# Agent attention, token mixing and routed experts on one core

A Trainium2 kernel in raw Bass, and a series of changes to it. Each change is traced through the code, then its result is given.

The kernel runs in phases, among them agent_attention, token_mixer, experts and combine, each of which gives every engine it uses its own instruction list and orders the lists with counting semaphores. In agent_attention, `pipelined` walks 16 pairs of batches, and each compute engine runs a fixed list of functions whose first number is how many turns the function lags. The tensor engine writes PSUM banks, the scalar and vector engines copy them to SBUF, GpSimd masks the values, and the vector engine's `add` puts each result into `resid`. In experts, `in_turns` walks blocks of 256 rows through transposed input, gate and up products, a split into two fp16 halves, and the outer product. Buffers and banks there are reused every second or fourth block, and each reuse waits for the count that marks the earlier read.

## The inputs

The reference program's inputs, by name, type and shape:

~~~text
x: float32 [32, 16, 32, 128]
L0_conv_coalition: int32 [16]
L0_conv_masks: int32 [5, 16, 16]
L0_conv_agent_temporal_mask: int32 [32, 32]
L0_conv_emb_W: float32 [16, 128]
L0_conv_Wq: float32 [128, 128]
L0_conv_bq: float32 [128]
L0_conv_Wk: float32 [128, 128]
L0_conv_bk: float32 [128]
L0_conv_Wv: float32 [128, 128]
L0_conv_bv: float32 [128]
L0_conv_Wo: float32 [128, 128]
L0_conv_bo: float32 [128]
L1_attn_Wq: float32 [128, 128]
L1_attn_bq: float32 [128]
L1_attn_Wk: float32 [128, 128]
L1_attn_bk: float32 [128]
L1_attn_Wv: float32 [128, 128]
L1_attn_bv: float32 [128]
L1_ffn_router_w: float32 [128, 8]
L1_ffn_router_b: float32 [8]
L1_ffn_gate_up_proj: float32 [8, 128, 512]
L1_ffn_gate_up_proj_bias: float32 [8, 512]
L1_ffn_down_proj: float32 [8, 256, 128]
L1_ffn_down_proj_bias: float32 [8, 128]
~~~

## The kernel

This version passes the check below. Parts that the changes do not touch are left out, as marked.

~~~python
from contextlib import ExitStack
import numpy as np
import concourse.bass as bass
from concourse import mybir
F32, F16, BF16, I32 = mybir.dt.float32, mybir.dt.float16, mybir.dt.bfloat16, mybir.dt.int32
ALU = mybir.AluOpType
ACT = mybir.ActivationFunctionType
AX = mybir.AxisListType
P = 128
B, A, T, C = 32, 16, 32, 128
H, HD = 8, 16
S = 5
TILES = A * T // P
TOK = A * T
PAIRS = B // 2
GROUP = 4
WS = 64.0
GN_EPS, LN_EPS, ATT_EPS = 1e-5, 1e-5, 1e-6
TABLE_STEP = 18
E, I = 8, 256
BLOCK = 256
REGION = B * TOK + BLOCK
BLOCKS = 2 * B * TOK // BLOCK + E
TURN = 8
TURNS = BLOCKS // TURN
NOW = TURN + 2
ROW = C + 4
LN_STEPS, ROUTE_STEPS, PLACE_STEPS = 7, 22, 15
NO_SLOT = 1e6
HALF = 64
CONST = {}
def _constants():
# ... lines 33 to 45 left out
    put(0, "eye_qk", np.tile(np.eye(A), (S, 1)))
# ... lines 47 to 49 left out
    put(1, "rank_of", np.tile(float(E) - np.arange(E), (P, 8)))
    put(1, "region", np.tile(np.arange(E) * float(REGION), (P, 8)))
    put(1, "block_no", np.tile(np.arange(BLOCKS) * 1.0, (P, 1)))
# ... lines 53 to 55 left out
EARLY, LATE = _constants()
class Named(dict):
    def __getattr__(self, name):
        return self[name]
# ... lines 60 to 62 left out
def need(eng, sem, count):
    if isinstance(count, int) and count <= 0:
        return
    eng.wait_ge(sem, count)
def most(count, top):
    return min(count, top) if isinstance(count, int) else count
def pipelined(eng, steps, depth, unroll, work):
    def body(m, n):
        for together in work:
            running = []
            for stage, f, *args in together if isinstance(together, list) else [together]:
                if not isinstance(m, int) or 0 <= m - stage < steps:
                    running.append(f(m - stage, (n - stage) % unroll, *args) or iter(()))
            while running:
                for one in running[:2]:
                    if next(one, "end") == "end":
                        running.remove(one)
    for m in range(depth):
        body(m, m)
    with eng.Fori(0, (steps - depth) // unroll) as turn:
        for n in range(depth, depth + unroll):
            body(unroll * turn + n, n)
    for m in range(steps, steps + depth - 1):
        body(m, m)
def agent_attention(nc, cst, resid, ones16, x, coalition, masks, emb_W, Wq, bq, Wk, bk, Wv, bv, Wo, bo, consts):
    with ExitStack() as ctx:
        def sb(name, shape, dt=F32):
            return ctx.enter_context(nc.sbuf_tensor(name, shape, dt))
        def sem(name):
            return ctx.enter_context(nc.semaphore(name))
# ... lines 93 to 97 left out
        bq_par = sb("bq_par", [P, 2])
        bk_pair = sb("bk_pair", [P, 4])
        bo_row = sb("bo_row", [1, C])
        brow = sb("brow", [1, C])
        bo_hl = sb("bo_hl", [64, TOK], F16)
        inv16 = sb("inv16", [64, P], F16)
        emb16 = sb("emb16", [A, C])
        embT = sb("embT", [P, A])
        coal = sb("coal", [A, 1], I32)
        shift = sb("shift", [P, B, A])
        gst6 = sb("gst6", [P, B, 6])
        gsum = sb("gsum", [P, 2, B])
        gmean = sb("gmean", [P, 2, B])
# ... lines 111 to 133 left out
        ps = ctx.enter_context(nc.psum_tensor("ps", [P, 8, TOK], F32))
        bank_xy, bank_q, bank_k, bank_vo, bank_s, bank_t, bank_d = (ps[:, n, :] for n in range(7))
        s = Named({n: sem(n) for n in """
            consts_in weights_in masks_in coal_in emb_in r0_in r1_in r2_in r3_in r4_in r5_in r6_in r7_in x0_in x1_in
            setup_v spread_done half_set setup_pe gT_psum gst_done gvar_done gsum_done gmean_psum rstd_done
            xT_psum xi_done q_psum k_psum v_psum q0_done q1_done km_done v32_done vm_done
            s_psum rmax_done sm_done e_done et_psum et_done d_psum recip_done w_psum pm_done
            o_psum o32_done ot_psum ot32_done y_psum x1_done""".split()})
        x_in = [s.x0_in, s.x1_in]
        r_in = [s.r0_in, s.r1_in, s.r2_in, s.r3_in, s.r4_in, s.r5_in, s.r6_in, s.r7_in]
        block = ctx.enter_context(nc.Block())
        @block.sync
        def _(sp):
            sp.dma_start(cst[:], consts).then_inc(s.consts_in, 16)
            sp.dma_start(coal[:], coalition.rearrange("(a o) -> a o", o=1)).then_inc(s.coal_in, 16)
            sp.dma_start(mraw[:], masks.rearrange("s q k -> (s q) k")).then_inc(s.masks_in, 16)
            for n, w in enumerate((Wq, Wk, Wv, Wo)):
                sp.dma_start(w_f[:, n, :], w).then_inc(s.weights_in, 16)
            for n, v in enumerate((bq, bk, bv)):
                sp.dma_start(bias0[:, n:n + 1], v.rearrange("(c o) -> c o", o=1)).then_inc(s.weights_in, 16)
            sp.dma_start(bo_row[:], bo.rearrange("(o c) -> o c", o=1)).then_inc(s.weights_in, 16)
            for g, loaded in enumerate(r_in):
                part = slice(GROUP * g, GROUP * (g + 1))
                sp.dma_start(resid[:, part, :], x_tok[part].rearrange("b p c -> p b c")).then_inc(loaded, 16)
            def second_pass(m):
                for u in range(2):
                    need(sp, s.xT_psum, 2 * m + u - 1)
                    sp.dma_start(xb[:, u, :], x_tok[2 * m + u]).then_inc(x_in[u], 16)
            second_pass(0)
            with sp.Fori(1, PAIRS) as m:
                second_pass(m)
        @block.gpsimd
        def _(pool):
            g = nc.gpsimd
            g.memset(half[:], -0.5).then_inc(s.half_set, 1)
            pool.wait_ge(s.coal_in, 16)
            g.indirect_dma_start(emb16[:], None, emb_W, bass.IndirectOffsetOnAxis(ap=coal[:], axis=0)).then_inc(s.emb_in, 16)
            pool.wait_ge(s.half_set, 1)
            pool.wait_ge(s.gvar_done, 1)
            g.tensor_tensor(rstd[:], gtmp[:, 1, :], half[:], ALU.pow).then_inc(s.rstd_done, 1)
            def values(k, ring, u):
                e, slot = 2 * k + u, 2 * ring + u
                need(pool, s.v32_done, e + 1)
                need(pool, s.o_psum, e - 1)
                full = v32[:, slot, :].rearrange("p (n d) -> p n d", d=HD)
                mask = pair_of[:, 0:1].rearrange("p (n d) -> p n d", d=1).to_broadcast([P, TILES * H, HD])
                g.tensor_tensor(vm[:, u, :, 0, :], full, mask, ALU.mult)
                for n in range(1, 4):
                    ins = g.tensor_scalar(vm[:, u, :, n, :], full, pair_of[:, n:n + 1], None, ALU.mult)
                ins.then_inc(s.vm_done, 1)
            pipelined(pool, PAIRS, 4, 3, [(2, values, 0), (2, values, 1)])
        @block.scalar
        def _(act):
            a = nc.scalar
            def exp(k, ring, u):
                c = 2 * k + u
                need(act, s.sm_done, c + 1)
                a.activation(sm[:, u, :], sm[:, u, :], ACT.Exp, scale=HD ** -0.5).then_inc(s.e_done, 1)
            def et(k, ring, u):
                c = 2 * k + u
                need(act, s.et_psum, c + 1)
                need(act, s.pm_done, c - 1)
                a.activation(pt[:, u, :], bank_t, ACT.Copy).then_inc(s.et_done, 1)
            def odd_queries(k, ring):
                need(act, s.q_psum, 2 * k + 2)
                need(act, s.s_psum, 2 * k)
                for r in range(2):
                    ins = a.activation(qm[:, 1, :, r, :], bank_q.rearrange("p (t a) -> p t a", a=A), ACT.Identity,
                                       bias=bq_par[:, r:r + 1], scale=parity[:, r:r + 1])
                ins.then_inc(s.q1_done, 1)
            def keys(k, ring, u):
                b = 2 * k + u
                need(act, s.k_psum, b + 1)
                need(act, s.s_psum, b - 1)
                for n in range(4):
                    ins = a.activation(km[:, u, :, n, :], bank_k.rearrange("p (t a) -> p t a", a=A), ACT.Identity,
                                       bias=bk_pair[:, n:n + 1], scale=pair_of[:, n:n + 1])
                ins.then_inc(s.km_done, 1)
            def v(k, ring, u):
                b, slot = 2 * k + u, 2 * ring + u
                need(act, s.v_psum, b + 1)
                need(act, s.vm_done, b - 5)
                a.activation(v32[:, slot, :], bank_vo, ACT.Copy).then_inc(s.v32_done, 1)
            def o(k, ring, u):
                e = 2 * k + u
                need(act, s.o_psum, e + 1)
                need(act, s.ot_psum, e - 1)
                a.activation(o32[:, u, :].rearrange("p (n h d) -> p h n d", n=4, h=H), bank_vo.rearrange("p (h n d) -> p h n d", n=4, h=H),
                             ACT.Copy, scale=1.0 / S).then_inc(s.o32_done, 1)
            def ot(k, ring, u):
                e = 2 * k + u
                need(act, s.ot_psum, e + 1)
                need(act, s.y_psum, e - 1)
                a.activation(ot32[:, u, :], bank_t, ACT.Copy).then_inc(s.ot32_done, 1)
            act.wait_ge(s.setup_v, TABLE_STEP)
            pipelined(act, PAIRS, 4, 3, [
                (1, exp, 0), (3, o, 0), (1, et, 0), (1, exp, 1), (0, keys, 0), (3, o, 1), (1, et, 1),
                (0, v, 0), (3, ot, 0), (0, odd_queries), (3, ot, 1), (0, keys, 1), (0, v, 1),
            ])
        @block.tensor
        def _(pe):
            t = nc.tensor
            def first(g):
                pe.wait_ge(r_in[g], 16)
# ... lines 238 to 243 left out
            first(0)
            pe.wait_ge(s.setup_v, 4)
            t.matmul(ps[:, 4, 0:S * A], mrep[:], ident[0:S * A, 0:S * A], start=True, stop=True).then_inc(s.setup_pe, 1)
            pe.wait_ge(s.emb_in, 16)
            t.transpose(ps[:, 5, 0:A], emb16[:], ident[0:A, 0:A]).then_inc(s.setup_pe, 1)
            pe.wait_ge(s.weights_in, 16 * 8)
            t.matmul(ps[0:1, 6, 0:C], bias0[:, 2:3], w_f[:, 3, :], start=True, stop=True).then_inc(s.setup_pe, 1)
            for g in range(1, B // GROUP):
                first(g)
            pe.wait_ge(s.setup_v, TABLE_STEP)
            pe.wait_ge(s.gst_done, B)
            for q in range(A):
                last = t.transpose(ps[0:HALF, q // 4, (q % 4) * P:(q % 4 + 1) * P], msum[:, q, :], ident)
            last.then_inc(s.setup_pe, 1)
            pe.wait_ge(s.gsum_done, 1)
            t.matmul(ps[:, 7, 0:2 * B], group, gsum[:].rearrange("p n b -> p (n b)"), start=True, stop=True).then_inc(s.gmean_psum, 1)
            pe.wait_ge(s.spread_done, 1)
            def xT(k, ring, u):
                b = 2 * k + u
                need(pe, x_in[u], 16 * k + 16)
                need(pe, s.xi_done, b)
                need(pe, s.x1_done, b - 6 - u)
                for j in range(TILES):
                    at = bank_xy[:, j * P:(j + 1) * P].rearrange("p (g a) -> p a g", a=A)
                    last = t.transpose(at, xb[:, u, j * P:(j + 1) * P], ident)
                last.then_inc(s.xT_psum, 1)
            def qk(k, ring, u):
                c = 2 * k + u
                need(pe, s.q1_done if u else s.q0_done, k + 1)
                need(pe, s.km_done, c + 1)
                need(pe, s.sm_done, c)
                for n in range(T // TILES):
                    for j in range(TILES):
                        at = j * (T // TILES) + n
                        last = t.matmul(bank_s[32 * j:32 * j + 32, n * 64:(n + 1) * 64], qm[:, u, at].rearrange("p r a -> p (r a)"),
                                        km[:, u, at].rearrange("p n a -> p (n a)"), start=True, stop=True)
                last.then_inc(s.s_psum, 1)
            def q_k(k, ring, u):
                b = 2 * k + u
                need(pe, s.xi_done, b + 1)
                if u:
                    need(pe, s.q0_done, k + 1)
                else:
                    need(pe, s.q1_done, k)
                t.matmul(bank_q, w_f[:, 0, :], xi[:, u, :], start=True, stop=True).then_inc(s.q_psum, 1)
                need(pe, s.km_done, b)
                t.matmul(bank_k, w_f[:, 1, :], xi[:, u, :], start=True, stop=True).then_inc(s.k_psum, 1)
            def v(k, ring, u):
                b = 2 * k + u
                need(pe, s.xi_done, b + 1)
# ... lines 294 to 297 left out
                last.then_inc(s.v_psum, 1)
            def et(k, ring, u):
                c = 2 * k + u
                need(pe, s.e_done, c + 1)
# ... lines 302 to 305 left out
                    last = t.transpose(bank_t[:, n * P:(n + 1) * P], sm[:, u, n * P:(n + 1) * P], ident)
                last.then_inc(s.et_psum, 1)
            def sums(k, ring):
                need(pe, s.et_done, 2 * k + 2)
                need(pe, s.pm_done, 2 * k)
                e4 = pt[:].rearrange("p u (g q) -> p q u g", q=A)
                for n in range(A // 2):
                    for r in range(2):
                        q, lo = r * A // 2 + n, HALF * r
                        last = t.matmul(bank_d[lo:lo + HALF, n * 64:(n + 1) * 64], msum[:, q, :], e4[:, q], start=True, stop=True)
                last.then_inc(s.d_psum, 1)
            def weights(k, ring):
                need(pe, s.recip_done, k + 1)
                need(pe, s.pm_done, 2 * k)
                for n in range(A // 2):
                    for r in range(2):
                        lo = HALF * r
                        last = t.matmul(ps[:, 6 + r, n * 64:(n + 1) * 64], mspread[lo:lo + S * 8, n, :],
                                        recip[lo:lo + S * 8, n, :], start=True, stop=True)
                last.then_inc(s.w_psum, 1)
            def pv(k, ring, u):
                e = 2 * k + u
                need(pe, s.pm_done, e + 1)
                need(pe, s.vm_done, e + 1)
                if u:
# ... lines 331 to 333 left out
                for h in range(H):
                    for j in range(TILES):
                        n = (h // 2) * 8 + j * 2 + h % 2
                        last = t.matmul(bank_vo[32 * j:32 * j + 32, h * 64:(h + 1) * 64], pm[:, u, n].rearrange("p r a -> p (r a)"),
                                        vm[:, u, j * H + h].rearrange("p n d -> p (n d)"), start=True, stop=True)
                last.then_inc(s.o_psum, 1)
            def ot(k, ring, u):
                e = 2 * k + u
                need(pe, s.o32_done, e + 1)
# ... lines 343 to 345 left out
                for n in range(4):
                    at = bank_t.rearrange("p (j a n r) -> p n j r a", j=TILES, n=4, r=2)[:, n]
                    last = t.transpose(at, o32[:, u, n * P:(n + 1) * P], ident)
                last.then_inc(s.ot_psum, 1)
            def y(k, ring, u):
                e = 2 * k + u
                need(pe, s.ot32_done, e + 1)
                need(pe, s.x1_done, e)
                if u == 0:
                    need(pe, s.xi_done, most(e + 8, B))
                t.matmul(bank_xy, inv16[:], bo_hl[:], start=True, stop=False)
                for j in range(TILES):
                    last = t.matmul(bank_xy[:, j * P:(j + 1) * P], ot32[:, u, j * P:(j + 1) * P], w_f[:, 3, :], start=False, stop=j == TILES - 1)
                last.then_inc(s.y_psum, 1)
            pipelined(pe, PAIRS, 4, 3, [
                (1, qk, 0), (3, pv, 0), (0, xT, 0), (2, weights), (1, qk, 1), (0, xT, 1), (1, et, 0), (0, q_k, 0),
                (1, et, 1), (3, pv, 1), (3, ot, 0), (1, sums), (0, v, 0), (0, q_k, 1), (3, ot, 1), (3, y, 0),
                (0, v, 1), (3, y, 1),
            ])
        @block.vector
        def _(dve):
            v = nc.vector
            steps = [0]
            def step(ins):
                ins.then_inc(s.setup_v, 1)
                steps[0] += 1
                dve.wait_ge(s.setup_v, steps[0])
            dve.wait_ge(s.consts_in, 16)
            dve.wait_ge(s.masks_in, 16)
# ... lines 375 to 382 left out
            step(v.tensor_scalar(bk_pair[:], pair_of, bias0[:, 1:2], None, ALU.mult))
            dve.wait_ge(s.setup_pe, 1)
            step(v.tensor_copy(mkq[:].rearrange("p s q -> p (s q)"), ps[:, 4, 0:S * A]))
            for n in range(8):
# ... lines 387 to 389 left out
            assert steps[0] == TABLE_STEP
            dve.wait_ge(s.setup_pe, 2)
            step(v.tensor_copy(embT[:], ps[:, 5, 0:A]))
            dve.wait_ge(s.setup_pe, 3)
            step(v.tensor_tensor(brow[:], ps[0:1, 6, 0:C], bo_row[:], ALU.add))
            step(v.tensor_scalar(brow[:], brow[:], WS, None, ALU.mult))
# ... lines 396 to 401 left out
            for b in range(B):
                dve.wait_ge(s.gT_psum, b + 1)
                v.bn_stats(gst6[:, b, :], ps[:, b % 4, :]).then_inc(s.gst_done, 1)
            dve.wait_ge(s.gst_done, B)
            even, dev_even, odd, dev_odd = (gst6[:, :, n] for n in (1, 2, 4, 5))
# ... lines 407 to 411 left out
            v.tensor_tensor(gsum[:, 0, :], even, odd, ALU.add).then_inc(s.gsum_done, 1)
            dve.wait_ge(s.setup_pe, 4)
            for q4 in range(4):
                lo, n = HALF * (q4 // 2), 4 * (q4 % 2)
                ins = v.tensor_copy(mspread[lo:lo + HALF, n:n + 4, :], ps[0:HALF, q4, :].rearrange("p (n c) -> p n c", n=4))
            ins.then_inc(s.spread_done, 1)
            dve.wait_ge(s.spread_done, 1)
            dve.wait_ge(s.gmean_psum, 1)
            v.tensor_copy(gmean[:].rearrange("p n b -> p (n b)"), ps[:, 7, 0:2 * B]).then_inc(s.gst_done, 1)
            dve.wait_ge(s.gst_done, B + 1)
            step(v.tensor_tensor(gtmp[:, 0, :], gmean[:, 0, :], gmean[:, 0, :], ALU.mult))
            v.scalar_tensor_tensor(gtmp[:, 1, :], gmean[:, 1, :], GN_EPS, gtmp[:, 0, :], ALU.add, ALU.subtract).then_inc(s.gvar_done, 1)
            dve.wait_ge(s.rstd_done, 1)
            step(v.scalar_tensor_tensor(nmr[:], gmean[:, 0, :], -1.0, rstd[:], ALU.mult, ALU.mult))
            step(v.tensor_tensor(shift[:], embT[:].rearrange("p (o a) -> p o a", o=1).to_broadcast([P, B, A]),
                                 nmr[:].rearrange("p (b o) -> p b o", o=1).to_broadcast([P, B, A]), ALU.add))
            def xi_(k, ring, u):
                b = 2 * k + u
                need(dve, s.xT_psum, b + 1)
                need(dve, s.v_psum, b - 1)
                v.scalar_tensor_tensor(xi[:, u, :].rearrange("p (t a) -> p t a", a=A), bank_xy.rearrange("p (t a) -> p t a", a=A),
                                       rstd[:, bass.ds(b, 1)],
                                       shift[:, bass.ds(b, 1), :].to_broadcast([P, T, A]), ALU.mult, ALU.add).then_inc(s.xi_done, 1)
            def even_queries(k, ring):
                need(dve, s.q_psum, 2 * k + 1)
                need(dve, s.s_psum, 2 * k - 1)
                for r in range(2):
                    ins = v.tensor_scalar(qm[:, 0, :, r, :], bank_q.rearrange("p (t a) -> p t a", a=A), parity[:, r:r + 1],
                                          bq_par[:, r:r + 1], ALU.mult, ALU.add)
                ins.then_inc(s.q0_done, 1)
            def shifted(k, ring, u):
                c = 2 * k + u
                need(dve, s.s_psum, c + 1)
                s3 = bank_s.rearrange("p (g n k) -> p g n k", n=4, k=A)
                v.tensor_reduce(rmax[:, u, :], bank_s.rearrange("p (t k) -> p t k", k=A), AX.X, ALU.max).then_inc(s.rmax_done, 1)
                need(dve, s.rmax_done, c + 1)
                need(dve, s.et_psum, c - 1)
                v.tensor_tensor(sm[:, u, :].rearrange("p (n g k) -> p g n k", n=4, k=A), s3,
                                rmax[:, u, :].rearrange("p (g n o) -> p g n o", n=4, o=1).to_broadcast([P, T // 4, 4, A]), ALU.subtract).then_inc(s.sm_done, 1)
            def p(k, ring, u):
                need(dve, s.w_psum, k + 1)
# ... lines 453 to 455 left out
                for r in range(2):
                    ins = v.scalar_tensor_tensor(pm[:, u, :, r, :], e3, parity[:, r:r + 1], w, ALU.mult, ALU.mult)
                ins.then_inc(s.pm_done, 1)
            def reciprocals(k, ring):
                need(dve, s.d_psum, k + 1)
                need(dve, s.w_psum, k)
                v.reciprocal(recip[:].rearrange("p n g -> p (n g)"), bank_d).then_inc(s.recip_done, 1)
            def add(k, ring, u):
                e = 2 * k + u
                need(dve, s.y_psum, e + 1)
                r = resid[:, e, :]
                v.tensor_tensor(r, bank_xy, r, ALU.add).then_inc(s.x1_done, 1)
            for loaded in r_in:
                dve.wait_ge(loaded, 16)
            pipelined(dve, PAIRS, 4, 3, [
                (1, shifted, 0), (0, xi_, 0), (2, p, 0), (1, shifted, 1), (0, xi_, 1), (2, p, 1), (0, even_queries),
                (1, reciprocals), (3, add, 0), (3, add, 1),
            ])
def chain(eng, sem, base):
    done = [0]
    def step(ins, wait=True):
        ins.then_inc(sem, 1)
        done[0] += 1
        if wait:
            eng.wait_ge(sem, base + done[0])
    return step
def woven_chain(eng, sem, base):
    done = [0]
    def step(ins, wait=True):
        ins.then_inc(sem, 1)
        done[0] += 1
        count = base + done[0]
        yield
        if wait:
            eng.wait_ge(sem, count)
    return step
def token_mixer(nc, cst, resid, ones16, ident, late, ffn, rows_dram, Wq, bq, Wk, bk, Wv, bv, router_w, router_b,
# ... lines 493 to 495 left out
    with ExitStack() as ctx:
        def sb(name, shape, dt=F32):
            return ctx.enter_context(nc.sbuf_tensor(name, shape, dt))
# ... lines 499 to 535 left out
        ps = ctx.enter_context(nc.psum_tensor("m_ps", [P, 8, TOK], F32))
        bank_x, bank_q, banks_kv, bank_s, banks_o, bank_r = ps[:, 0], ps[:, 1], ps[:, 2:4], ps[:, 4], ps[:, 5:7], ps[:, 7]
        s = Named({n: ctx.enter_context(nc.semaphore("m_" + n)) for n in """
# ... lines 539 to 545 left out
        def _(sp):
            sp.dma_start(cst[:], late).then_inc(s.late_in, 16)
            sp.dma_start(wq[:], Wq).then_inc(s.small_in, 16)
            sp.dma_start(wkv[:, 0, :], Wk).then_inc(s.small_in, 16)
            sp.dma_start(wkv[:, 1, :], Wv).then_inc(s.small_in, 16)
            sp.dma_start(wr[:], router_w).then_inc(s.small_in, 16)
            sp.dma_start(bq_col[:], bq.rearrange("(c o) -> c o", o=1)).then_inc(s.small_in, 16)
            sp.dma_start(bkv_f[:, 0, :], bk.rearrange("(o c) -> o c", o=1)).then_inc(s.small_in, 16)
            sp.dma_start(bkv_f[:, 1, :], bv.rearrange("(o c) -> o c", o=1)).then_inc(s.small_in, 16)
            sp.dma_start(rb[:], router_b.rearrange("(o e) -> o e", o=1).to_broadcast([P, E])).then_inc(s.small_in, 16)
            sp.dma_start(w1_f[:], gate_up.rearrange("e c i -> c e i")).then_inc(s.w1_in, 16)
            sp.dma_start(w2_f[:], down.rearrange("e (n i) c -> i e n c", n=2)).then_inc(s.w2_in, 16)
            sp.dma_start(b1_f[:], gate_up_bias.rearrange("(o e) i -> o (e i)", o=1)).then_inc(s.b_in, 16)
            sp.dma_start(b2_f[:], down_bias.rearrange("(o e) c -> o (e c)", o=1)).then_inc(s.b_in, 16)
            sp.wait_ge(s.set_v, 10)
            sp.dma_start(rows_dram[E * REGION:E * REGION + BLOCK].rearrange("(n p) w -> p n w", p=P), ffn["nobody"][:]).then_inc(s.nobody_in, 16)
            sp.wait_ge(s.table, 2)
            for e in range(E):
                row = sp.value_load(ffn["tail_i"][0:1, e:e + 1], min_val=e * REGION, max_val=(e + 1) * REGION - BLOCK)
                sp.dma_start(rows_dram[bass.ds(row, BLOCK)].rearrange("(n p) w -> p n w", p=P), ffn["nobody"][:]).then_inc(s.nobody_in, 16)
            sp.wait_ge(s.nobody_in, 16 * (E + 1))
        @block.gpsimd
        def _(pool):
            g = nc.gpsimd
            g.memset(half[:], -0.5).then_inc(s.set_g, 1)
            g.memset(b1_hl[:], 0.0).then_inc(s.b_zero, 1)
            g.memset(b2_hl[:], 0.0).then_inc(s.b_zero, 1)
            pool.wait_ge(s.set_g, 1)
            def biases_low(k, ring):
                if not isinstance(k, int) or k != 2:
                    return
                pool.wait_ge(s.bh_done, 2)
                g.tensor_tensor(b1_f[:], b1_f[:], b1_row[0:1, :], ALU.subtract).then_inc(s.bl_done, 1)
                g.tensor_tensor(b2_f[:], b2_f[:], b2_row[0:1, :], ALU.subtract).then_inc(s.bl_done, 1)
            def power(k, ring, n, stat, steps, norm, pow_done):
                pool.wait_ge(stat, steps * (k + 1))
                need(pool, norm, 2 * k)
                g.tensor_tensor(stw[:, n, 5, :], stw[:, n, 4, :], half[:], ALU.pow).then_inc(pow_done, 1)
            def rows_ready(k, ring):
                pool.wait_ge(s.place_done, k + 1)
                pool.wait_ge(s.lo_done, 2 * k + 2)
                need(pool, s.rows_out, 16 * 16 * k)
            def send(k, ring, u):
                slot = 2 * ring + u
                for j in range(TILES):
                    for n in range(2):
                        g.indirect_dma_start(rows_dram, bass.IndirectOffsetOnAxis(ap=place[:, slot, j, n:n + 1], axis=0),
                                             rows[:, slot, j, :], None).then_inc(s.rows_out, 16)
            pipelined(pool, PAIRS, 6, 2, [
                (5, rows_ready), (3, power, 1, s.stat2, LN_STEPS, s.norm2, s.pow2),
                (0, power, 0, s.stat1, LN_STEPS, s.norm1, s.pow1), (0, biases_low), (5, send, 0), (5, send, 1),
            ])
            pool.wait_ge(s.rows_out, 16 * 16 * PAIRS)
# ... lines 599 to 635 left out
            def q(k, ring, u):
                b = 2 * k + u
                need(act, s.q_psum, b + 1)
                need(act, s.qf_done, b)
                a.activation(ef[:, 0, :], bank_q, ACT.Exp, bias=bq_col[:]).then_inc(s.qe_done, 1)
                a.activation(rf[:, 0, :], bank_q, ACT.Relu, bias=bq_col[:]).then_inc(s.qe_done, 1)
# ... lines 642 to 681 left out
            def q(k, ring, u):
                b = 2 * k + u
                need(pe, s.xt_done, b + 1)
                need(pe, s.qe_done, 2 * b)
                t.matmul(bank_q, wq[:], xt[:, u, :], start=True, stop=True).then_inc(s.q_psum, 1)
# ... lines 687 to 927 left out
META_STEPS = 4
def in_turns(eng, *stages, start=None):
    def turn(m, exists):
        if start:
            start(m)
        for p in range(TURN):
            for lag, f in stages:
                if exists(TURN * m + p - lag):
                    f(TURN * m + p - lag, (p - lag) % 4, (p - lag) % TURN)
    turn(0, lambda k: k >= 0)
    with eng.Fori(1, TURNS) as m:
        turn(m, lambda k: True)
    turn(TURNS, lambda k: k < BLOCKS)
def experts(nc, ident, ffn, rows_dram, res_dram):
    w1_hl, b1_hl, w2_hl, b2_hl = ffn["w1_hl"], ffn["b1_hl"], ffn["w2_hl"], ffn["b2_hl"]
    with ExitStack() as ctx:
        def sb(name, shape, dt=F32):
            return ctx.enter_context(nc.sbuf_tensor(name, shape, dt))
        ident16 = sb("e_ident16", [P, P], F16)
        ones16 = sb("e_ones16", [P, BLOCK], F16)
        xg = sb("e_xg", [P, 4, 2, ROW])
        xt = sb("e_xt", [P, 2, 2, BLOCK], F16)
        sig = sb("e_sig", [P, 2, 2 * BLOCK])
        gs = sb("e_gs", [P, 2, 2 * BLOCK])
        hid = sb("e_hid", [P, 2, 2 * BLOCK])
        hid_hl = sb("e_hid_hl", [P, 2, 2, 2, BLOCK], F16)
        first_choice = sb("e_first", [P, 2, 2])
        wt = sb("e_wt", [P, 4, 2])
        dest = sb("e_dest", [P, 4, 2], I32)
        y = sb("e_y", [P, 4, 2, C])
        one, held = sb("e_one", [1, 1]), sb("e_held", [1, 1])
        ps = ctx.enter_context(nc.psum_tensor("e_ps", [P, 8, 2 * BLOCK], F32))
        s = Named({n: ctx.enter_context(nc.semaphore("e_" + n)) for n in """
            set_v set_g held x0_in x1_in x2_in x3_in xT xt_done g_psum u_psum sig_done gs_done hid_done hh_done
            hl_done y_psum y_done meta r0_out r1_out r2_out r3_out""".split()})
        x_in = [s.x0_in, s.x1_in, s.x2_in, s.x3_in]
        r_out = [s.r0_out, s.r1_out, s.r2_out, s.r3_out]
        block = ctx.enter_context(nc.Block())
        @block.sync
        def _(sp):
            def load(m):
                for i in range(4):
                    row = sp.value_load(ffn["first_i"][0:1, bass.ds(4 * m + i, 1)], min_val=0, max_val=E * REGION)
                    need(sp, s.meta, META_STEPS * (4 * m + i - 3))
                    sp.dma_start(xg[:, i], rows_dram[bass.ds(row, BLOCK)].rearrange("(n p) w -> p n w", p=P)).then_inc(x_in[i], 16)
            load(0)
            with sp.Fori(1, BLOCKS // 4) as m:
                load(m)
        @block.gpsimd
        def _(pool):
            nc.gpsimd.memset(one[:], 0.0).then_inc(s.set_g, 1)
            pool.wait_ge(s.set_g, 1)
            def send(m):
                for i in range(4):
                    need(pool, s.held, 4 * m + i)
                    pool.wait_ge(s.y_done, 4 * m + i + 1)
                    nc.gpsimd.tensor_tensor(held[:], one[:], one[:], ALU.mult).then_inc(s.held, 1)
                    for n in range(2):
                        nc.gpsimd.indirect_dma_start(res_dram, bass.IndirectOffsetOnAxis(ap=dest[:, i, n:n + 1], axis=0),
                                                     y[:, i, n, :], None, bounds_check=2 * B * TOK - 1, oob_is_err=False).then_inc(r_out[i], 16)
            send(0)
            with pool.Fori(1, BLOCKS // 4) as m:
                send(m)
            for r in r_out:
                pool.wait_ge(r, 16 * 2 * BLOCKS // 4)
        @block.tensor
        def _(pe):
            t = nc.tensor
            pe.wait_ge(s.set_v, 2)
            now = []
            def look_up(m):
                word = pe.value_load(ffn["turn_i"][0:1, 0, bass.ds(m, 1)], min_val=0, max_val=E ** NOW - 1)
                now[:] = [(word // E ** n) % E for n in range(NOW)]
            def xT(k, i, j):
                pe.wait_ge(x_in[i], 4 * (k - i) + 16)
                need(pe, s.xt_done, k - 1)
                dst = ps[:, i % 2, 0:BLOCK].bitcast(F16).rearrange("p (l n c) -> p l n c", l=2, n=2)
                src = xg[:, i].bitcast(F16)
                for l in range(2):
                    for n in range(2):
                        last = t.transpose(dst[:, l, n], src[:, n, l * C:(l + 1) * C], ident16[:])
                last.then_inc(s.xT, 1)
            def inner(k, i, j):
                e = now[2 + (j + 1) % TURN]
                need(pe, s.xt_done, k + 1)
                x2 = [xt[:, i % 2, l, :] for l in range(2)]
                for bank, part, free, psum in ((2, 0, s.gs_done, s.g_psum), (4, 2, s.hid_done, s.u_psum)):
                    need(pe, free, k - 1)
                    for n in range(2):
                        at = (part + n) * P
                        o = ps[:, bank + i % 2, n * BLOCK:(n + 1) * BLOCK]
                        hi, lo = (w1_hl[:, bass.ds(e, 1), l, at:at + P].rearrange("p o c -> p (o c)") for l in range(2))
                        t.matmul(o, b1_hl[:, bass.ds(e, 1), at:at + P].rearrange("p o c -> p (o c)"), ones16[:], start=True, stop=False)
                        t.matmul(o, hi, x2[0], start=False, stop=False)
                        t.matmul(o, hi, x2[1], start=False, stop=False)
                        last = t.matmul(o, lo, x2[0], start=False, stop=True)
                    last.then_inc(psum, 1)
            def outer(k, i, j):
                e = now[(j + 3) % TURN]
                need(pe, s.hl_done, k + 1)
                need(pe, s.y_done, k - 1)
                for n in range(2):
                    o = ps[:, 6 + i % 2, n * C:(n + 1) * C]
                    t.matmul(o, ones16[:, 0:P], b2_hl[:, bass.ds(e, 1), :].rearrange("p o c -> p (o c)"), start=True, stop=False)
                    for q in range(2):
                        hi, lo = (hid_hl[:, i % 2, l, q, n * P:(n + 1) * P] for l in range(2))
                        whi, wlo = (w2_hl[:, bass.ds(e, 1), l, q, :].rearrange("p o c -> p (o c)") for l in range(2))
                        t.matmul(o, hi, whi, start=False, stop=False)
                        t.matmul(o, hi, wlo, start=False, stop=False)
                        last = t.matmul(o, lo, whi, start=False, stop=q == 1)
                last.then_inc(s.y_psum, 1)
            in_turns(pe, (0, xT), (1, inner), (3, outer), start=look_up)
        @block.scalar
        def _(act):
            a = nc.scalar
            def x(k, i, j):
                need(act, s.xT, k + 1)
                need(act, s.u_psum, k - 1)
                a.activation(xt[:, i % 2].rearrange("p l c -> p (l c)"), ps[:, i % 2, 0:BLOCK].bitcast(F16), ACT.Copy).then_inc(s.xt_done, 1)
            def sigmoid(k, i, j):
                need(act, s.g_psum, k + 1)
                need(act, s.gs_done, k - 1)
                a.activation(sig[:, i % 2], ps[:, 2 + i % 2], ACT.Sigmoid, scale=1.702 / WS).then_inc(s.sig_done, 1)
            def high(k, i, j):
                need(act, s.hid_done, k + 1)
                need(act, s.y_psum, k - 1)
                need(act, s.hl_done, k - 1)
                a.activation(hid_hl[:, i % 2, 0].rearrange("p q c -> p (q c)"), hid[:, i % 2], ACT.Copy).then_inc(s.hh_done, 1)
            def result(k, i, j):
                need(act, s.y_psum, k + 1)
                need(act, s.meta, META_STEPS * (k + 1))
                need(act, r_out[i], 8 * (k - i))
                for n in range(2):
                    ins = a.activation(y[:, i, n, :], ps[:, 6 + i % 2, n * C:(n + 1) * C], ACT.Copy, scale=wt[:, i, n:n + 1])
                ins.then_inc(s.y_done, 1)
            in_turns(act, (0, x), (2, high), (1, sigmoid), (4, result))
        @block.vector
        def _(dve):
            v = nc.vector
            step = chain(dve, s.set_v, 0)
            step(v.tensor_copy(ident16[:], ident))
            step(v.memset(ones16[:], 1.0))
            def meta(k, i, j):
                need(dve, x_in[i], 4 * (k - i) + 16)
                need(dve, s.xT, k + 1)
                need(dve, s.y_done, k - 3)
                need(dve, r_out[i], 8 * (k - i))
                step = chain(dve, s.meta, META_STEPS * k)
                word = lambda n: xg[:, i, :, C + n]
                one = first_choice[:, i % 2]
                step(v.tensor_scalar(one, word(2), ffn["expert"][:, bass.ds(k, 1)], None, ALU.is_equal))
                step(v.tensor_tensor(wt[:, i], one, word(1), ALU.mult), False)
                step(v.tensor_tensor(dest[:, i], word(3), one, ALU.subtract))
                step(v.tensor_tensor(wt[:, i], wt[:, i], word(0), ALU.add), False)
            def gated(k, i, j):
                need(dve, s.sig_done, k + 1)
                need(dve, s.hid_done, k - 1)
                v.scalar_tensor_tensor(gs[:, i % 2], ps[:, 2 + i % 2], 1.0 / (WS * WS), sig[:, i % 2], ALU.mult, ALU.mult).then_inc(s.gs_done, 1)
                need(dve, s.gs_done, k + 1)
                need(dve, s.u_psum, k + 1)
                need(dve, s.hl_done, k - 1)
                need(dve, s.hh_done, k - 1)
                v.scalar_tensor_tensor(hid[:, i % 2], ps[:, 4 + i % 2], WS, gs[:, i % 2], ALU.add, ALU.mult).then_inc(s.hid_done, 1)
            def low(k, i, j):
                need(dve, s.hh_done, k + 1)
                need(dve, s.y_psum, k - 1)
                v.tensor_tensor(hid_hl[:, i % 2, 1].rearrange("p q c -> p (q c)"), hid[:, i % 2],
                                hid_hl[:, i % 2, 0].rearrange("p q c -> p (q c)"), ALU.subtract).then_inc(s.hl_done, 1)
            in_turns(dve, (2, meta), (2, low), (1, gated))
def combine(nc, resid, res_dram, out):
    out_tok = out.rearrange("b a (tl j) c -> b (a tl) (j c)", j=TILES)
    res_tok = res_dram.rearrange("(b p j n) c -> b p (j n c)", p=P, j=TILES, n=2)
    with ExitStack() as ctx:
        yb = ctx.enter_context(nc.sbuf_tensor("c_y", [P, 4, 2 * TOK], F32))
        s = Named({n: ctx.enter_context(nc.semaphore("c_" + n)) for n in
# ... lines 1103 to 1106 left out
        def _(sp):
            def load(m):
                for i in range(4):
                    need(sp, s.both_done, 4 * m + i - 3)
                    sp.dma_start(yb[:, i, :], res_tok[4 * m + i]).then_inc(y_in[i], 16)
            load(0)
            with sp.Fori(1, B // 4) as m:
                load(m)
        @block.vector
        def _(dve):
            with dve.Fori(0, B // 4) as m:
                for i in range(4):
                    b = 4 * m + i
                    y4 = yb[:, i, :].rearrange("p (j n c) -> p j n c", j=TILES, n=2)
                    r = resid[:, b, :].rearrange("p (j c) -> p j c", j=TILES)
                    dve.wait_ge(y_in[i], 16 * m + 16)
                    nc.vector.tensor_tensor(r, r, y4[:, :, 0, :], ALU.add).then_inc(s.one_done, 1)
                    dve.wait_ge(s.one_done, b + 1)
                    nc.vector.tensor_tensor(r, r, y4[:, :, 1, :], ALU.add).then_inc(s.both_done, 1)
        @block.scalar
        def _(act):
            with act.Fori(0, B) as b:
                act.wait_ge(s.both_done, b + 1)
                act.dma_start(out_tok[b], resid[:, b, :]).then_inc(s.out_done, 16)
            act.wait_ge(s.out_done, 16 * B)
def build(nc, t):
    rows_dram = nc.dram_tensor("rows", (E * REGION + BLOCK, ROW), F32, kind="Internal").ap()
    res_dram = nc.dram_tensor("results", (2 * B * TOK, C), F32, kind="Internal").ap()
    with ExitStack() as ctx:
        def sb(name, shape, dt=F32):
            return ctx.enter_context(nc.sbuf_tensor(name, shape, dt))
# ... lines 1138 to 1157 left out
_INS = """x L0_conv_coalition L0_conv_masks L0_conv_emb_W L0_conv_Wq L0_conv_bq L0_conv_Wk L0_conv_bk L0_conv_Wv L0_conv_bv
    L0_conv_Wo L0_conv_bo L1_attn_Wq L1_attn_bq L1_attn_Wk L1_attn_bk L1_attn_Wv L1_attn_bv L1_ffn_router_w L1_ffn_router_b
    L1_ffn_gate_up_proj L1_ffn_gate_up_proj_bias L1_ffn_down_proj L1_ffn_down_proj_bias""".split()
def kernel(**inputs):
# ... lines 1162 to 1165 left out
    for name, a in [(n, inputs[n]) for n in _INS] + [("early", EARLY), ("late", LATE)]:
        a = np.ascontiguousarray(a)
        arrays[f"in_{name}"] = a
        tensors[name] = nc.dram_tensor(f"in_{name}", a.shape, mybir.dt.from_np(a.dtype), kind="ExternalInput").ap()
    tensors["out"] = nc.dram_tensor("out_0", (B, A, T, C), F32, kind="ExternalOutput").ap()
# ... lines 1171 to 1173 left out
~~~

## The check

Each version is built for the chip and then run in the instruction-level simulator with its race detector on. The run must end, and the outputs must be finite and agree with the reference within bounds. A version can fail by a data race (a PSUM bank conflict among them), a semaphore race, a deadlock, NaN or inf, wrong values, a read of memory that it has not written, or a refusal by the build. The simulator fills memory that was never written with NaN and refuses most reads of bytes that still belong to an earlier tile.

## Change 1, to the kernel above

~~~diff
--- before.py
+++ after.py
@@ -194,13 +194,12 @@
                 need(act, s.et_psum, c + 1)
                 need(act, s.pm_done, c - 1)
                 a.activation(pt[:, u, :], bank_t, ACT.Copy).then_inc(s.et_done, 1)
-            def odd_queries(k, ring):
-                need(act, s.q_psum, 2 * k + 2)
-                need(act, s.s_psum, 2 * k)
-                for r in range(2):
-                    ins = a.activation(qm[:, 1, :, r, :], bank_q.rearrange("p (t a) -> p t a", a=A), ACT.Identity,
-                                       bias=bq_par[:, r:r + 1], scale=parity[:, r:r + 1])
-                ins.then_inc(s.q1_done, 1)
+            def q(k, ring, u):
+                b = 2 * k + u
+                need(act, s.q_psum, b + 1)
+                need(act, s.s_psum, b - 1)
+                a.activation(qm[:, u, :, 1, :], bank_q.rearrange("p (t a) -> p t a", a=A), ACT.Identity,
+                             bias=bq_par[:, 1:2], scale=parity[:, 1:2]).then_inc(s.q1_done, 1)
             def keys(k, ring, u):
                 b = 2 * k + u
                 need(act, s.k_psum, b + 1)
@@ -227,8 +226,8 @@
                 a.activation(ot32[:, u, :], bank_t, ACT.Copy).then_inc(s.ot32_done, 1)
             act.wait_ge(s.setup_v, TABLE_STEP)
             pipelined(act, PAIRS, 4, 3, [
-                (1, exp, 0), (3, o, 0), (1, et, 0), (1, exp, 1), (0, keys, 0), (3, o, 1), (1, et, 1),
-                (0, v, 0), (3, ot, 0), (0, odd_queries), (3, ot, 1), (0, keys, 1), (0, v, 1),
+                (1, exp, 0), (3, o, 0), (1, et, 0), (1, exp, 1), (0, q, 0), (0, keys, 0), (3, o, 1), (1, et, 1),
+                (0, v, 0), (3, ot, 0), (0, q, 1), (3, ot, 1), (0, keys, 1), (0, v, 1),
             ])
         @block.tensor
         def _(pe):
@@ -269,7 +268,8 @@
                 last.then_inc(s.xT_psum, 1)
             def qk(k, ring, u):
                 c = 2 * k + u
-                need(pe, s.q1_done if u else s.q0_done, k + 1)
+                need(pe, s.q0_done, c + 1)
+                need(pe, s.q1_done, c + 1)
                 need(pe, s.km_done, c + 1)
                 need(pe, s.sm_done, c)
                 for n in range(T // TILES):
@@ -281,10 +281,8 @@
             def q_k(k, ring, u):
                 b = 2 * k + u
                 need(pe, s.xi_done, b + 1)
-                if u:
-                    need(pe, s.q0_done, k + 1)
-                else:
-                    need(pe, s.q1_done, k)
+                need(pe, s.q0_done, b)
+                need(pe, s.q1_done, b)
                 t.matmul(bank_q, w_f[:, 0, :], xi[:, u, :], start=True, stop=True).then_inc(s.q_psum, 1)
                 need(pe, s.km_done, b)
                 t.matmul(bank_k, w_f[:, 1, :], xi[:, u, :], start=True, stop=True).then_inc(s.k_psum, 1)
@@ -432,13 +430,12 @@
                 v.scalar_tensor_tensor(xi[:, u, :].rearrange("p (t a) -> p t a", a=A), bank_xy.rearrange("p (t a) -> p t a", a=A),
                                        rstd[:, bass.ds(b, 1)],
                                        shift[:, bass.ds(b, 1), :].to_broadcast([P, T, A]), ALU.mult, ALU.add).then_inc(s.xi_done, 1)
-            def even_queries(k, ring):
-                need(dve, s.q_psum, 2 * k + 1)
-                need(dve, s.s_psum, 2 * k - 1)
-                for r in range(2):
-                    ins = v.tensor_scalar(qm[:, 0, :, r, :], bank_q.rearrange("p (t a) -> p t a", a=A), parity[:, r:r + 1],
-                                          bq_par[:, r:r + 1], ALU.mult, ALU.add)
-                ins.then_inc(s.q0_done, 1)
+            def q(k, ring, u):
+                b = 2 * k + u
+                need(dve, s.q_psum, b + 1)
+                need(dve, s.s_psum, b - 1)
+                v.tensor_scalar(qm[:, u, :, 0, :], bank_q.rearrange("p (t a) -> p t a", a=A), parity[:, 0:1], bq_par[:, 0:1],
+                                ALU.mult, ALU.add).then_inc(s.q0_done, 1)
             def shifted(k, ring, u):
                 c = 2 * k + u
                 need(dve, s.s_psum, c + 1)
@@ -468,8 +465,8 @@
             for loaded in r_in:
                 dve.wait_ge(loaded, 16)
             pipelined(dve, PAIRS, 4, 3, [
-                (1, shifted, 0), (0, xi_, 0), (2, p, 0), (1, shifted, 1), (0, xi_, 1), (2, p, 1), (0, even_queries),
-                (1, reciprocals), (3, add, 0), (3, add, 1),
+                (1, shifted, 0), (0, xi_, 0), (2, p, 0), (1, shifted, 1), (0, xi_, 1), (2, p, 1), (0, q, 0),
+                (1, reciprocals), (0, q, 1), (3, add, 0), (3, add, 1),
             ])
 def chain(eng, sem, base):
     done = [0]
~~~

The change splits the query copy by half instead of by batch: for every batch the vector engine's q fills qm[:, u, :, 0, :] and the scalar engine's q fills qm[:, u, :, 1, :]. Two things are to be checked: whether both engines may read bank_q between the same two q_k matmuls, and whether the q0_done and q1_done waits can all be met in the new orders.

`bank_q` is `ps[:, 1, :]`: 512 fp32 values per partition, 2048 bytes, so exactly one PSUM bank on all 128 partitions. `q_k` fills it for batch b and raises q_psum to b + 1. The vector engine's `q` waits with `need(dve, s.q_psum, b + 1)` and `need(dve, s.s_psum, b - 1)`; the scalar engine's `q` waits for the same two counts. Both semaphores are raised by the tensor engine. Neither reader waits for the other's q0_done or q1_done, so at b = 0 a single increment of q_psum releases both.

Their writes go to different halves of `qm`, but each reads the whole of `bank_q`. The PSUM page of the Trainium skill counts two engines reading the same bank and quadrant at once as a collision, and the hardware does not arbitrate.

Each of q0_done and q1_done rises once per batch. `q_k` asks both for b and `qk` asks both for c + 1, so the counts fit. They hold back only the tensor engine. Nothing orders the two reads of `bank_q`, which is a data race.

Verdict: it fails with a data race.

Result: the version failed with a data race.

~~~text
PsumBankConflict: PSUM bank conflict (core 0): Activation READ(ps) and the earlier DVE READ(ps) both use PSUM bank 1, partitions 0-31, and nothing orders them: the earlier instruction is DVE instruction #75 and engine Activation is only synchronized with DVE instructions through #73. Two engines may not access one 2048-byte PSUM bank within the same 32-partition quadrant at the same time, reads included and whether or not their bytes overlap (here partitions 0-127 on DVE and 0-127 on Activation): the bank is one single-ported RAM per partition and the hardware does not arbitrate. On trn2 the NEFF runs to completion and NRT reports TRAINIUM_NC_ERROR_TYPE_PSUM_COLLISION (NRT_EXEC_COMPLETED_WITH_ERR, code 1004), a colliding read can return corrupted data and a colliding Activation or DVE write is mostly dropped; measured for every pairing of a PE write, an Activation read or write and a DVE read or write in one block, clean across quadrants and across banks. Order the two with a semaphore wait, or put them on different banks. (neuron-cc's scheduler fences such pairs, in a pass concourse does not run; Tile serializes the accesses to each PSUM bank.)
[cut]
~~~

## Change 2, to the kernel above

~~~diff
--- before.py
+++ after.py
@@ -15,6 +15,7 @@
 PAIRS = B // 2
 GROUP = 4
 WS = 64.0
+QG = 1.702
 GN_EPS, LN_EPS, ATT_EPS = 1e-5, 1e-5, 1e-6
 TABLE_STEP = 18
 E, I = 8, 256
@@ -358,9 +359,9 @@
                     last = t.matmul(bank_xy[:, j * P:(j + 1) * P], ot32[:, u, j * P:(j + 1) * P], w_f[:, 3, :], start=False, stop=j == TILES - 1)
                 last.then_inc(s.y_psum, 1)
             pipelined(pe, PAIRS, 4, 3, [
-                (1, qk, 0), (3, pv, 0), (0, xT, 0), (2, weights), (1, qk, 1), (0, xT, 1), (1, et, 0), (0, q_k, 0),
-                (1, et, 1), (3, pv, 1), (3, ot, 0), (1, sums), (0, v, 0), (0, q_k, 1), (3, ot, 1), (3, y, 0),
-                (0, v, 1), (3, y, 1),
+                (1, qk, 0), (3, pv, 0), (0, xT, 0), (2, weights), (1, qk, 1), (3, pv, 1), (1, et, 0), (0, q_k, 0),
+                (0, xT, 1), (1, et, 1), (0, v, 0), (3, ot, 0), (1, sums), (3, y, 0), (3, ot, 1), (0, v, 1),
+                (0, q_k, 1), (3, y, 1),
             ])
         @block.vector
         def _(dve):
@@ -468,8 +469,8 @@
             for loaded in r_in:
                 dve.wait_ge(loaded, 16)
             pipelined(dve, PAIRS, 4, 3, [
-                (1, shifted, 0), (0, xi_, 0), (2, p, 0), (1, shifted, 1), (0, xi_, 1), (2, p, 1), (0, even_queries),
-                (1, reciprocals), (3, add, 0), (3, add, 1),
+                (1, shifted, 0), (0, xi_, 0), (2, p, 0), (1, shifted, 1), (2, p, 1), (0, xi_, 1), (0, even_queries),
+                (3, add, 0), (1, reciprocals), (3, add, 1),
             ])
 def chain(eng, sem, base):
     done = [0]
@@ -947,8 +948,7 @@
         ones16 = sb("e_ones16", [P, BLOCK], F16)
         xg = sb("e_xg", [P, 4, 2, ROW])
         xt = sb("e_xt", [P, 2, 2, BLOCK], F16)
-        sig = sb("e_sig", [P, 2, 2 * BLOCK])
-        gs = sb("e_gs", [P, 2, 2 * BLOCK])
+        act_g = sb("e_act", [P, 2, 2 * BLOCK])
         hid = sb("e_hid", [P, 2, 2 * BLOCK])
         hid_hl = sb("e_hid_hl", [P, 2, 2, 2, BLOCK], F16)
         first_choice = sb("e_first", [P, 2, 2])
@@ -958,7 +958,7 @@
         one, held = sb("e_one", [1, 1]), sb("e_held", [1, 1])
         ps = ctx.enter_context(nc.psum_tensor("e_ps", [P, 8, 2 * BLOCK], F32))
         s = Named({n: ctx.enter_context(nc.semaphore("e_" + n)) for n in """
-            set_v set_g held x0_in x1_in x2_in x3_in xT xt_done g_psum u_psum sig_done gs_done hid_done hh_done
+            set_v set_g held x0_in x1_in x2_in x3_in xT xt_done g_psum u_psum act_done hid_done hh_done
             hl_done y_psum y_done meta r0_out r1_out r2_out r3_out""".split()})
         x_in = [s.x0_in, s.x1_in, s.x2_in, s.x3_in]
         r_out = [s.r0_out, s.r1_out, s.r2_out, s.r3_out]
@@ -1011,7 +1011,7 @@
                 e = now[2 + (j + 1) % TURN]
                 need(pe, s.xt_done, k + 1)
                 x2 = [xt[:, i % 2, l, :] for l in range(2)]
-                for bank, part, free, psum in ((2, 0, s.gs_done, s.g_psum), (4, 2, s.hid_done, s.u_psum)):
+                for bank, part, free, psum in ((2, 0, s.act_done, s.g_psum), (4, 2, s.hid_done, s.u_psum)):
                     need(pe, free, k - 1)
                     for n in range(2):
                         at = (part + n) * P
@@ -1044,15 +1044,15 @@
                 need(act, s.xT, k + 1)
                 need(act, s.u_psum, k - 1)
                 a.activation(xt[:, i % 2].rearrange("p l c -> p (l c)"), ps[:, i % 2, 0:BLOCK].bitcast(F16), ACT.Copy).then_inc(s.xt_done, 1)
-            def sigmoid(k, i, j):
+            def gate(k, i, j):
                 need(act, s.g_psum, k + 1)
-                need(act, s.gs_done, k - 1)
-                a.activation(sig[:, i % 2], ps[:, 2 + i % 2], ACT.Sigmoid, scale=1.702 / WS).then_inc(s.sig_done, 1)
+                need(act, s.hid_done, k - 1)
+                a.activation(act_g[:, i % 2], ps[:, 2 + i % 2], ACT.Silu, scale=QG / WS).then_inc(s.act_done, 1)
             def high(k, i, j):
                 need(act, s.hid_done, k + 1)
                 need(act, s.y_psum, k - 1)
                 need(act, s.hl_done, k - 1)
-                a.activation(hid_hl[:, i % 2, 0].rearrange("p q c -> p (q c)"), hid[:, i % 2], ACT.Copy).then_inc(s.hh_done, 1)
+                a.activation(hid_hl[:, i % 2, 0].rearrange("p q c -> p (q c)"), hid[:, i % 2], ACT.Copy, scale=1.0 / (WS * QG)).then_inc(s.hh_done, 1)
             def result(k, i, j):
                 need(act, s.y_psum, k + 1)
                 need(act, s.meta, META_STEPS * (k + 1))
@@ -1060,7 +1060,7 @@
                 for n in range(2):
                     ins = a.activation(y[:, i, n, :], ps[:, 6 + i % 2, n * C:(n + 1) * C], ACT.Copy, scale=wt[:, i, n:n + 1])
                 ins.then_inc(s.y_done, 1)
-            in_turns(act, (0, x), (2, high), (1, sigmoid), (4, result))
+            in_turns(act, (0, x), (2, high), (1, gate), (4, result))
         @block.vector
         def _(dve):
             v = nc.vector
@@ -1080,19 +1080,16 @@
                 step(v.tensor_tensor(dest[:, i], word(3), one, ALU.subtract))
                 step(v.tensor_tensor(wt[:, i], wt[:, i], word(0), ALU.add), False)
             def gated(k, i, j):
-                need(dve, s.sig_done, k + 1)
-                need(dve, s.hid_done, k - 1)
-                v.scalar_tensor_tensor(gs[:, i % 2], ps[:, 2 + i % 2], 1.0 / (WS * WS), sig[:, i % 2], ALU.mult, ALU.mult).then_inc(s.gs_done, 1)
-                need(dve, s.gs_done, k + 1)
+                need(dve, s.act_done, k + 1)
                 need(dve, s.u_psum, k + 1)
                 need(dve, s.hl_done, k - 1)
                 need(dve, s.hh_done, k - 1)
-                v.scalar_tensor_tensor(hid[:, i % 2], ps[:, 4 + i % 2], WS, gs[:, i % 2], ALU.add, ALU.mult).then_inc(s.hid_done, 1)
+                v.scalar_tensor_tensor(hid[:, i % 2], ps[:, 4 + i % 2], WS, act_g[:, i % 2], ALU.add, ALU.mult).then_inc(s.hid_done, 1)
             def low(k, i, j):
                 need(dve, s.hh_done, k + 1)
                 need(dve, s.y_psum, k - 1)
-                v.tensor_tensor(hid_hl[:, i % 2, 1].rearrange("p q c -> p (q c)"), hid[:, i % 2],
-                                hid_hl[:, i % 2, 0].rearrange("p q c -> p (q c)"), ALU.subtract).then_inc(s.hl_done, 1)
+                v.scalar_tensor_tensor(hid_hl[:, i % 2, 1].rearrange("p q c -> p (q c)"), hid[:, i % 2], 1.0 / (WS * QG),
+                                       hid_hl[:, i % 2, 0].rearrange("p q c -> p (q c)"), ALU.mult, ALU.subtract).then_inc(s.hl_done, 1)
             in_turns(dve, (2, meta), (2, low), (1, gated))
 def combine(nc, resid, res_dram, out):
     out_tok = out.rearrange("b a (tl j) c -> b (a tl) (j c)", j=TILES)
~~~

The change reorders the tensor and vector work lists in agent_attention, and in experts replaces the sigmoid and product by one Silu, with its scale moved into high and low. Two things are to be checked: whether xi[:, u] stays intact until both v and q_k have read it, and whether hid_hl still holds the same product after 1.0 / (WS * QG) is applied.

In the new tensor list `(0, v, 1)` stands before `(0, q_k, 1)`, so for u = 1 `need(dve, s.v_psum, b - 1)` in `xi_` does not cover the read by `q_k` of batch b - 2. `xi_` also has `need(dve, s.xT_psum, b + 1)`. `xT` of batch b is issued one turn after both `v` and `q_k` of batch b - 2. The TensorE page of the Trainium skill states that matmuls complete in program order, and a transpose is a matmul. That count therefore covers both reads, for either u, and `xi[:, u]` stays intact.

Call the gate bank G and the up bank U. The product was (U + WS) · G / WS² · sigmoid(1.702 G / WS). Silu of QG · G / WS is that argument times its sigmoid, so `hid` is now WS · QG times the old product. `high` and `low` both multiply by `1.0 / (WS * QG)`, and `hid_hl` holds the old high part and its remainder.

`gate` waits for hid_done k - 1 before reusing an `act_g` slot, and `inner` waits for act_done k - 1 before rewriting G.

Verdict: it passes the check.

Result: the version passed the check.

## Change 3, on top of change 2

~~~diff
--- before.py
+++ after.py
@@ -139,7 +139,7 @@
             setup_v spread_done half_set setup_pe gT_psum gst_done gvar_done gsum_done gmean_psum rstd_done
             xT_psum xi_done q_psum k_psum v_psum q0_done q1_done km_done v32_done vm_done
             s_psum rmax_done sm_done e_done et_psum et_done d_psum recip_done w_psum pm_done
-            o_psum o32_done ot_psum ot32_done y_psum x1_done""".split()})
+            o_psum o32_done ot_psum ot32_done y_psum bo_done biased x1_done""".split()})
         x_in = [s.x0_in, s.x1_in]
         r_in = [s.r0_in, s.r1_in, s.r2_in, s.r3_in, s.r4_in, s.r5_in, s.r6_in, s.r7_in]
         block = ctx.enter_context(nc.Block())
@@ -228,8 +228,8 @@
                 a.activation(ot32[:, u, :], bank_t, ACT.Copy).then_inc(s.ot32_done, 1)
             act.wait_ge(s.setup_v, TABLE_STEP)
             pipelined(act, PAIRS, 4, 3, [
-                (1, exp, 0), (3, o, 0), (1, et, 0), (1, exp, 1), (0, keys, 0), (3, o, 1), (1, et, 1),
-                (0, v, 0), (3, ot, 0), (0, odd_queries), (3, ot, 1), (0, keys, 1), (0, v, 1),
+                (1, exp, 0), (3, o, 0), (3, o, 1), (1, et, 0), (1, exp, 1), (1, et, 1), (0, v, 0), (3, ot, 0),
+                (0, keys, 0), (3, ot, 1), (0, v, 1), (0, odd_queries), (0, keys, 1),
             ])
         @block.tensor
         def _(pe):
~~~

The change declares the semaphores bo_done and biased, which nothing uses yet, and reorders the scalar engine's list so that o runs earlier and keys and odd_queries later. Two things are to be checked: whether every wait in the new scalar order can be met by the tensor engine's order, and whether bank_vo, bank_t, bank_q and bank_k are each read before being overwritten.

Within a turn the tensor engine issues pv 0, pv 1, et 0, q_k 0, et 1, v 0, ot 0, sums, y 0, ot 1, v 1, q_k 1, y 1. The scalar list now runs o 0, o 1, et 0, et 1, v 0, ot 0, keys 0, ot 1, v 1, odd_queries, keys 1, which follows that order, with keys 0 later than its matmul. Both exp calls depend on qk 0 and qk 1, ahead of et 0. In return, q_k 1 needs km_done from keys 0, which needs nothing beyond ot 0. y 1 needs ot 1, and odd_queries needs q_k 1, issued before y 1. No wait points forward.

`q_k` rewrites `bank_q` only after q0_done or q1_done, and `bank_k` only after `need(pe, s.km_done, b)`. For `bank_vo` and `bank_t`, o32_done, v32_done, et_done and ot32_done are each raised by one function on the read itself, u = 0 before u = 1. No tensor line changes, so each count asked for stands for the same read. Among these readers the order changes only for o 1, which moves earlier.

Verdict: it passes the check.

Result: the version passed the check.

## Change 4, on top of change 3

~~~diff
--- before.py
+++ after.py
@@ -102,6 +102,7 @@
         brow = sb("brow", [1, C])
         bo_hl = sb("bo_hl", [64, TOK], F16)
         inv16 = sb("inv16", [64, P], F16)
+        bo_all = sb("bo_all", [P, TOK])
         emb16 = sb("emb16", [A, C])
         embT = sb("embT", [P, A])
         coal = sb("coal", [A, 1], I32)
@@ -182,7 +183,12 @@
                 for n in range(1, 4):
                     ins = g.tensor_scalar(vm[:, u, :, n, :], full, pair_of[:, n:n + 1], None, ALU.mult)
                 ins.then_inc(s.vm_done, 1)
-            pipelined(pool, PAIRS, 4, 3, [(2, values, 0), (2, values, 1)])
+            def biased(k, ring, u):
+                need(pool, s.biased, 2 * k + u)
+                r = resid[:, 2 * k + u, :]
+                g.tensor_tensor(r, r, bo_all[:], ALU.add).then_inc(s.biased, 1)
+            pool.wait_ge(s.bo_done, 1)
+            pipelined(pool, PAIRS, 4, 3, [(2, values, 0), (2, biased, 0), (2, values, 1), (2, biased, 1)])
         @block.scalar
         def _(act):
             a = nc.scalar
@@ -256,6 +262,8 @@
             for q in range(A):
                 last = t.transpose(ps[0:HALF, q // 4, (q % 4) * P:(q % 4 + 1) * P], msum[:, q, :], ident)
             last.then_inc(s.setup_pe, 1)
+            pe.wait_ge(s.setup_v, TABLE_STEP + 7)
+            t.matmul(ps[:, 5, :], inv16[:], bo_hl[:], start=True, stop=True).then_inc(s.setup_pe, 1)
             pe.wait_ge(s.gsum_done, 1)
             t.matmul(ps[:, 7, 0:2 * B], group, gsum[:].rearrange("p n b -> p (n b)"), start=True, stop=True).then_inc(s.gmean_psum, 1)
             pe.wait_ge(s.spread_done, 1)
@@ -417,6 +425,8 @@
                 ins = v.tensor_copy(mspread[lo:lo + HALF, n:n + 4, :], ps[0:HALF, q4, :].rearrange("p (n c) -> p n c", n=4))
             ins.then_inc(s.spread_done, 1)
             dve.wait_ge(s.spread_done, 1)
+            dve.wait_ge(s.setup_pe, 5)
+            v.tensor_copy(bo_all[:], ps[:, 5, :]).then_inc(s.bo_done, 1)
             dve.wait_ge(s.gmean_psum, 1)
             v.tensor_copy(gmean[:].rearrange("p n b -> p (n b)"), ps[:, 7, 0:2 * B]).then_inc(s.gst_done, 1)
             dve.wait_ge(s.gst_done, B + 1)
@@ -464,6 +474,7 @@
             def add(k, ring, u):
                 e = 2 * k + u
                 need(dve, s.y_psum, e + 1)
+                need(dve, s.biased, e + 1)
                 r = resid[:, e, :]
                 v.tensor_tensor(r, bank_xy, r, ALU.add).then_inc(s.x1_done, 1)
             for loaded in r_in:
~~~

The change computes the broadcast output bias once into bo_all during setup and has a new GpSimd function, biased, add it to each resid batch before add. Two things are to be checked: whether the output bias reaches each resid batch exactly once, and whether setup_v reaches TABLE_STEP + 7 after bo_hl and inv16 are written and without waiting on the new matmul.

In `y`, `t.matmul(bank_xy, inv16[:], bo_hl[:], start=True, stop=False)` still writes the bias into all 512 columns of `bank_xy`, and the four matmuls over j accumulate onto it with `start=False`. `add` then adds `bank_xy` to `resid[:, e, :]`. The new setup matmul multiplies the same `inv16` and `bo_hl` into `ps[:, 5, :]`, and the copy moves that to `bo_all`. `biased` adds `bo_all` to `resid[:, 2 * k + u, :]` once for each of the 32 batches, and `need(dve, s.biased, e + 1)` puts `add` after it. Each batch therefore ends as its input plus attention plus the bias twice.

setup_v stands at 18 at `assert steps[0] == TABLE_STEP`. The printed steps for embT, brow and the scaled brow bring it to 21, and the new wait asks for 25. That wait, `dve.wait_ge(s.setup_pe, 5)` and bo_done order the filling of `bo_all` and its first read; none of them takes the bias out of `y`.

Every row of `resid` is off by one bias row, and the later phases start from it: the values are wrong.

Verdict: it gives wrong values.

Result: the version gave wrong values.

~~~text
output 0 (32, 16, 32, 128): relative error 2.744e-01 (under 2e-2 is asked for); farthest at (19, 4, 9, 64): 2.0604538917541504 for -2.063838243484497
~~~
